# A change to a kernel

A Trainium2 kernel in raw Bass. Each change is traced through the code before it is run; then its result is given, and at the end why.

## The inputs

From the reference program:

~~~python
kernel_name = 'mk_xattn_ffn_d4_seqx_r8_860b36'
~~~

The reference program's inputs, by name, type and shape:

~~~text
x: float32 [16, 64, 256]
ctx_2048: float32 [16, 64, 256]
mask_BxSxS2_ff0: float32 [16, 64, 64]
L0_ffn_w1: float32 [1024, 256]
L0_ffn_w2: float32 [256, 1024]
L1_ffn_gate_w: float32 [256, 8]
L1_ffn_w_gate: float32 [8, 256, 176]
L1_ffn_w_up: float32 [8, 256, 176]
L1_ffn_w_down: float32 [8, 176, 256]
L1_ffn_sw_gate: float32 [256, 352]
L1_ffn_sw_up: float32 [256, 352]
L1_ffn_sw_down: float32 [352, 256]
L2_xattn_gamma: float32 []
L2_ffn_router_w: float32 [256, 32]
L2_ffn_router_bias: float32 [32]
L2_ffn_w_gate: float32 [32, 256, 128]
L2_ffn_w_up: float32 [32, 256, 128]
L2_ffn_w_down: float32 [32, 128, 256]
L2_ffn_sw_gate: float32 [256, 256]
L2_ffn_sw_up: float32 [256, 256]
L2_ffn_sw_down: float32 [256, 256]
L3_xattn_wq: float32 [256, 256]
L3_xattn_bq: float32 [256]
L3_xattn_wk: float32 [256, 256]
L3_xattn_bk: float32 [256]
L3_xattn_wv: float32 [256, 256]
L3_xattn_bv: float32 [256]
L3_xattn_wo: float32 [256, 256]
L3_xattn_bo: float32 [256]
L3_ffn_gate_w: float32 [16, 256]
L3_ffn_sgate_w: float32 [1, 256]
L3_ffn_w13: float32 [16, 352, 256]
L3_ffn_w2: float32 [16, 256, 176]
L3_ffn_shared_gate_up_w: float32 [1408, 256]
L3_ffn_shared_down_w: float32 [256, 704]
~~~

## The kernel

This version passes the check below. Parts that the changes do not touch are left out, as marked.

~~~python
import numpy as np
from contextlib import ExitStack
import concourse.bass as bass
from concourse import mybir
F32 = mybir.dt.float32
F32R = mybir.dt.float32r
BF16 = mybir.dt.bfloat16
ALU = mybir.AluOpType
ACT = mybir.ActivationFunctionType
AX = mybir.AxisListType
P = 128
B, S, D = 16, 64, 256
T = B * S
NI = T // P
NK = D // P
HEADS, CH = 8, 8
# ... lines 17 to 19 left out
class Link:
    def __init__(self, eng, sem):
        self.eng, self.sem, self.count = eng, sem, 0
    def __call__(self, instruction):
        self.count += 1
        instruction.then_inc(self.sem, 1)
        self.eng.wait_ge(self.sem, self.count)
class Stage:
    def __init__(self, nc, ctx, name):
        self.nc, self.ctx, self.name = nc, ctx, name
    def sb(self, name, shape, dt=F32):
        return self.ctx.enter_context(self.nc.sbuf_tensor(f"{self.name}_{name}", shape, dt))
    def ps(self, name, shape=(P, 512)):
        return self.ctx.enter_context(self.nc.psum_tensor(f"{self.name}_{name}", list(shape), F32))
    def sem(self, name):
        handle = self.nc.alloc_semaphore(f"{self.name}_{name}")
        Stage.held.append(handle)
        return handle
    held = []
    @staticmethod
    def recycle(nc):
        nc.all_engine_barrier()
        nc.clear_and_free_semaphores(Stage.held)
        nc.all_engine_barrier()
        Stage.held = []
class Step:
    def __init__(self, g, r, n):
        self.g, self.r, self.n = g, r, n
    def __add__(self, by):
        return Step(self.g, self.r + by, self.n)
def lin(b, times, plus):
    return b.g * (b.n * times) + (b.r * times + plus) if isinstance(b, Step) else times * b + plus
def half(b):
    return b.g * (b.n // 2) + b.r // 2 if isinstance(b, Step) else b // 2
def slot(b, n):
    return (b.r if isinstance(b, Step) else b) % n
def uses(b, n):
    return b.g * (b.n // n) + b.r // n if isinstance(b, Step) else b // n
def wait(eng, sem, b, times, plus):
    value = lin(b, times, plus)
    if isinstance(b, Step) or value > 0:
        eng.wait_ge(sem, value)
def bc(ap, *dims):
    return bass.AP(ap.tensor, ap.offset, [list(ap.ap[0])] + [list(d) for d in dims])
class Norm:
    def __init__(self, st, x, xn):
        self.nc, self.x, self.xn = st.nc, x, xn
        self.stats = st.sb("ln_stats", [P, NI, 6])
        self.mv = st.sb("ln_mv", [P, NI, 2])
        self.var = st.sb("ln_var", [P, NI])
        self.root = st.sb("ln_root", [P, NI])
        self.tmp = st.sb("ln_tmp", [P, NI])
        self.var_ready = st.sem("ln_var_ready")
        self.root_ready = st.sem("ln_root_ready")
        self.xn_ready = st.sem("ln_xn_ready")
    def scalar(self, act):
        act.wait_ge(self.var_ready, 1)
        self.nc.scalar.activation(self.root[:], self.var[:], ACT.Sqrt).then_inc(self.root_ready, 1)
    def vector(self, dve, link):
# ... lines 79 to 85 left out
        v.tensor_scalar(self.var[:], self.mv[:, :, 1], LN_EPS, None, ALU.add).then_inc(self.var_ready, 1)
        dve.wait_ge(self.root_ready, 1)
# ... lines 88 to 92 left out
        for i in range(NI):
            v.tensor_scalar(self.xn[:, i, :], self.x[:, i, :], self.mv[:, i, 0:1], self.root[:, i:i + 1],
                            ALU.subtract, ALU.mult).then_inc(self.xn_ready, 1)
        dve.wait_ge(self.xn_ready, NI)
class Parts:
    def __init__(self, st, tag, dram, copies):
        self.nc, self.dram, self.copies = st.nc, dram, copies
        self.part = st.sb(f"{tag}_part", [P, 3, NI, D], BF16)
        self.rest = st.sb(f"{tag}_rest", [P, NI, D])
        self.hi_ready = st.sem(f"{tag}_hi_ready")
        self.rest_ready = st.sem(f"{tag}_rest_ready")
        self.mid_ready = st.sem(f"{tag}_mid_ready")
# ... lines 105 to 126 stand in the diff
            self.nc.vector.tensor_tensor(self.part[:, 2, t, :], self.rest[:, t, :], self.part[:, 1, t, :],
                                         ALU.subtract).then_inc(self.lo_ready, 1)
    def sync(self, sp):
        row = HEADS * CH * D
        n_blocks = len(self.copies)
        ready = [(self.hi_ready, 2), (self.mid_ready, 2), (self.lo_ready, 2)]
        count = 0
        for part in range(3):
            sp.wait_ge(*ready[part])
            for block in [n for n, p in enumerate(self.copies) if p == part]:
                for b2 in range(2):
                    dst = bass.AP(self.dram.tensor, self.dram.offset + (b2 * n_blocks + block) * row,
                                  [[D, HEADS * CH], [2 * n_blocks * row, NI], [1, D]])
                    sp.dma_start(dst, self.part[64 * b2:64 * b2 + 64, part, :, :]).then_inc(self.stored, 16)
                    count += 16
# ... lines 142 to 237 stand in the diff
    row = CH * HEADS * D
    outer = ExitStack()
    st = Stage(nc, outer, f"o{layer}")
    q = [st.sb(f"q{n}", [P, HEADS, D], BF16) for n in range(NB)]
    k = [st.sb(f"k{n}", [P, HEADS, D], BF16) for n in range(NB)]
    v = [st.sb(f"v{n}", [P, NK, HEADS, 32]) for n in range(NB)]
    loaded = [st.sem(f"loaded{n}") for n in range(NB)]
    k_zeroed = st.sem("k_zeroed")
    k_cleared = st.sem("k_cleared")
    q_cleared = st.sem("q_cleared")
    def load_q(sp, at, n):
        src = m.q_parts[bass.ds(at, 1), :, :]
        src = bass.AP(src.tensor, src.offset, [[0, 3], [HEADS * D, 3 * CH], [1, HEADS * D]])
        sp.dma_start(q[n][0:ROWS, :, :], src).then_inc(loaded[n], 16)
    def load_k(sp, at, n):
        src = m.k_dram_of(layer)[bass.ds(at, 1), :, :]
        src = bass.AP(src.tensor, src.offset, [[row, 3], [HEADS * D, 3 * CH], [1, HEADS * D]])
        sp.dma_start(k[n][0:ROWS, :, :], src).then_inc(loaded[n], 16)
# ... lines 256 to 284 stand in the diff
                    else:
# ... lines 286 to 313 stand in the diff
        p_max = [st.ps(f"p_max{n}") for n in range(2)]
        p_sc = [st.ps(f"p_sc{n}", [P, 2, 512]) for n in range(2)]
        p_out = st.ps("p_out")
        p_misc = st.ps("p_misc")
        neg_loaded = [st.sem(f"neg_loaded{n}") for n in range(2)]
# ... lines 319 to 328 stand in the diff
        pv_done = st.sem("pv_done")
        out_copied = st.sem("out_copied")
# ... lines 331 to 337 stand in the diff
            def _(sp):
                def load_neg(b):
                    n = slot(b, NB)
                    wait(sp, neg_done, b, 1, 1)
                    for part in range(3):
                        sp.dma_start(q[n][MAX_AT + part:MAX_AT + part + 1, :, :].rearrange("a h (t m) -> a (h t) m", m=P),
                                     neg[slot(b, 2)][:, part, :]).then_inc(neg_loaded[slot(b, 2)], 16)
# ... lines 345 to 347 left out
                with sp.Fori(0, LOOPS) as g:
                    for r in range(NB):
# ... lines 350 to 355 left out
                        if with_max:
                            sp.dma_start(q[n][MAX_AT:MAX_AT + 3, :, :],
                                         q[n][MAX_AT + 3:MAX_AT + 6, :, :]).then_inc(loaded[n], 16)
# ... lines 359 to 365 left out
            def _(pe):
                def max_scores(b, h):
                    if h == 0:
                        n = slot(b, NB)
                        u = uses(b, NB)
                        pe.wait_ge(loaded[n], u * 64 + 48)
                    wait(pe, max_taken, b, HEADS, h - 1)
                    for t in range(NK):
                        last = nc.tensor.matmul(p_max[h % 2][:, t * D:(t + 1) * D],
                                                q[slot(b, NB)][:, h, t * P:(t + 1) * P],
                                                k[slot(b, NB)][:, h, :], start=True, stop=True)
# ... lines 377 to 383 stand in the diff
                                        m.ident[:]).then_inc(turned, 1)
                def scores(b, pair):
                    if pair == 0:
                        if with_max:
                            pe.wait_ge(neg_loaded[slot(b, 2)], uses(b, 2) * 48 + 48)
                        else:
                            pe.wait_ge(loaded[slot(b, NB)], uses(b, NB) * 48 + 48)
                    wait(pe, exp_done, b, PAIRS, pair - 1)
# ... lines 392 to 397 left out
                def weigh(b, quarter):
                    odd, t = quarter // 2, quarter % 2
                    if quarter == 0:
                        wait(pe, exp_done, b, PAIRS, PAIRS)
                        wait(pe, out_copied, b, 1, 1)
                    for j in range(4):
                        h = 2 * j + odd
                        last = nc.tensor.matmul(p_out[32 * j:32 * j + 32, 0:D],
                                                v[slot(b, NB)][:, t, h, :],
                                                probs[slot(b, 2)][:, h, t, :],
                                                start=(quarter == 0), stop=(quarter == 3))
                    if quarter == 3:
                        last.then_inc(pv_done, 1)
                def place(b, part):
# ... lines 412 to 420 stand in the diff
                                                m.select[:, b2, part, :], out[b2][:],
                                                start=(b2 == 0), stop=(b2 == 1), skip_group_check=True)
# ... lines 423 to 462 stand in the diff
                    for b in range(2):
                        for h in range(HEADS):
                            max_scores(b, h)
                        turn_maxima(b)
                step(0, True, None, None)
                step(1, True, 0, None)
# ... lines 469 to 478 left out
            def _(act):
                def exps(b):
                    for pair in range(PAIRS):
                        wait(act, scored, b, PAIRS, pair + 1)
                        if pair == 0:
                            wait(act, pv_done, b, 1, 0)
                        nc.scalar.activation(
                            probs[slot(b, 2)][:, 2 * pair:2 * pair + 2, :, :].rearrange("p h t d -> p h (t d)"),
                            p_sc[pair % 2][:], ACT.Exp, scale=scale).then_inc(exp_done, 1)
                def copy_out(b):
# ... lines 489 to 502 stand in the diff
                copy_out(B - 1)
            @block.vector
            def _(dve):
                def take_max(b, h):
                    wait(dve, max_scored, b, HEADS, h + 1)
                    if h == 0:
                        wait(dve, turned, b, 1, -1)
# ... lines 510 to 557 stand in the diff
                    step(b, False, b - 2)
                add_tile(B - 1)
    outer.close()
class Mixture:
    def __init__(self, experts, top, hidden, shared):
        self.experts, self.top, self.hidden = experts, top, hidden
        self.shared_tiles = -(-shared // P)
        self.routed_tiles = experts * hidden // P
        self.tiles = self.shared_tiles + self.routed_tiles
        assert experts * hidden % P == 0 and self.tiles % 2 == 0
# ... lines 568 to 570 left out
        at = (t - self.shared_tiles) * P
# ... lines 572 to 582 left out
        last = nc.vector.max(eight[:, i, :], padded[:, i, :])
# ... lines 584 to 587 left out
        last = nc.vector.match_replace(picked[:, i, :], eight[:, i, :], padded[:, i, :], PAD)
    link(last)
def mixture(nc, m, a, layer):
# ... lines 591 to 594 left out
    with ExitStack() as outer:
        st = Stage(nc, outer, f"f{layer}")
        x_hi = st.sb("x_hi", [P, NK, T], F32R)
        x_lo = st.sb("x_lo", [P, NK, T], F32R)
        with ExitStack() as ctx:
            st = Stage(nc, ctx, f"r{layer}")
            norm = Norm(st, m.x, m.xn)
            x_t = st.sb("x_t", [P, NK, T])
            router = st.sb("router", [P, NK, n_logits])
            scores = st.sb("scores", [P, NI, E1])
# ... lines 605 to 608 left out
            total = st.sb("total", [P, NI])
# ... lines 610 to 613 left out
            chain = st.sem("chain")
            loaded = st.sem("loaded")
            turned = st.sem("turned")
# ... lines 617 to 634 left out
            with nc.Block() as block:
                @block.sync
                def _(sp):
                    sp.dma_start(router[:], a[f"router{layer}"]).then_inc(loaded, 16)
                    if layer == 2:
                        src = a["router_bias"]
                        sp.dma_start(bias[:], bass.AP(src.tensor, src.offset, [[0, P], [1, E]])).then_inc(loaded, 16)
                    sp.wait_ge(coef_t_ready, 2)
                    sp.dma_start(m.coef[0:E1, :], coef_t[:]).then_inc(stored, 16)
                    sp.wait_ge(stored, 16)
# ... lines 645 to 687 left out
                def _(dve):
# ... lines 689 to 719 left out
                    else:
# ... lines 721 to 737 left out
                        for q in range(4):
                            part = ranked[:].rearrange("p i (g q) -> p i g q", q=4)[:, :, :, q]
# ... lines 740 to 753 left out
        with ExitStack() as ctx:
# ... lines 755 to 789 left out
            with nc.Block() as block:
                @block.sync
                def _(sp):
                    coef_count = [0, 0]
                    for t in range(NT):
# ... lines 795 to 797 left out
                        for p0, p1, e in mx.rows(t):
                            src = m.coef[e:e + 1, :]
# ... lines 800 to 851 left out
                def _(act):
# ... lines 853 to 863 left out
                    def high(t, c):
                        wait(act, hid_done, t, 2, c + 1)
                        nc.scalar.activation(hid_hi[slot(t, 2)][c][:], hid[c][:], ACT.Copy).then_inc(hid_hi_done, 1)
# ... lines 867 to 895 left out
                    def weigh(t, c):
                        if c == 0:
                            pool.wait_ge(coef_loaded[slot(t, 2)], uses(t, 2) * 32 + 32)
                        wait(pool, gated_done, t, 2, c + 1)
                        nc.gpsimd.tensor_tensor(hid[c][:], gated[c][:], coef[slot(t, 2)][:, c * 512:(c + 1) * 512],
                                                ALU.mult).then_inc(hid_done, 1)
# ... lines 902 to 947 left out
    turned = st.sem("turned")
# ... lines 949 to 970 left out
    def scalar(act):
        for i in range(NI):
            act.wait_ge(turned, i + 1)
            if i >= 2:
                act.wait_ge(product, i - 1)
            nc.scalar.activation(turned_sb[i % 2][:], p_t[i % 2][:], ACT.Copy).then_inc(copied, 1)
    def vector(dve):
        for i in range(NI):
            dve.wait_ge(product, i + 1)
            emit(i, p_y[i % 2][:, 0:n_out]).then_inc(emitted, 1)
    return tensor, scalar, vector
def round_clip(nc, link, out, tmp, src, factor, low, high, last_inc=None):
# ... lines 983 to 1004 left out
        root = st0.sb("root", [P, NI])
# ... lines 1006 to 1026 left out
            sums = st.sb("sums", [P, 2])
            ones = st.sb("ones", [P, P])
# ... lines 1029 to 1036 left out
            chain = st.sem("chain")
# ... lines 1038 to 1044 left out
            turned = st.sem("turned")
# ... lines 1046 to 1052 left out
                def _(sp):
                    for n in range(2):
                        sp.dma_start(raw[n][:], a[f"ternary{n}"]).then_inc(loaded[n], 16)
                @block.gpsimd
                def _(pool):
                    nc.gpsimd.memset(ones[:], 1.0).then_inc(ones_set, 1)
# ... lines 1059 to 1144 left out
            chain = st.sem("chain")
# ... lines 1146 to 1153 left out
                def _(pe):
                    tensor(pe, lambda i: (hq_ready, i + 1))
                @block.scalar
                def _(act):
                    act.wait_ge(to_root[0], 1)
                    nc.scalar.activation(root[:], root_in[:], ACT.Sqrt).then_inc(to_root[1], 1)
                    scalar(act)
                @block.vector
                def _(dve):
                    link = Link(dve, chain)
                    activation_scale(link, root_in, to_root, dve, INNER, 1)
                    for i in range(NI):
                        round_clip(nc, link, hq[:, i, :], tmp[i % 2][:], h[:, i, :], factor[:, i:i + 1],
                                   -128.0, 127.0, hq_ready)
                    vector(dve)
XH, XC, L = 16, 16, 64
# ... lines 1170 to 1173 left out
def quantized_attention(nc, m, a):
    with ExitStack() as outer:
# ... lines 1176 to 1187 left out
        with ExitStack() as ctx:
# ... lines 1189 to 1204 left out
            chain = st.sem("chain")
# ... lines 1206 to 1209 left out
            turned = st.sem("turned")
# ... lines 1211 to 1217 left out
            with nc.Block() as block:
                @block.sync
                def _(sp):
# ... lines 1221 to 1226 left out
                    for n, name in enumerate(("xq_b", "xo_b", "xv_b")):
                        src = a[name]
# ... lines 1229 to 1238 left out
                    for n in range(2):
                        src = m.scales[n:n + 1, :]
# ... lines 1241 to 1244 left out
                def _(pool):
                    nc.gpsimd.memset(v_pairs[:], 0.0).then_inc(zeroed, 1)
                    pool.wait_ge(zeroed, 1)
                    for odd in range(2):
                        nc.gpsimd.memset(v_pairs[64 * odd:64 * odd + 64, :, :, 2 * XC + odd], 1.0).then_inc(zeroed, 1)
# ... lines 1250 to 1289 left out
                def _(dve):
# ... lines 1291 to 1310 left out
                    for pair in range(B // 2):
                        dve.wait_ge(v_done, pair + 1)
                        for odd in range(2):
                            part = slice(64 * odd, 64 * odd + 64)
                            src = p_v[pair % 2][part, :].rearrange("p (b q s c) -> p b q s c", b=2, s=2, c=XC)
# ... lines 1316 to 1323 left out
        with ExitStack() as ctx:
            st = Stage(nc, ctx, "c2")
            norm = Norm(st, m.x, m.xn)
            tmp = st.sb("tmp", [P, NI, D])
            chain = st.sem("chain")
# ... lines 1329 to 1338 left out
                def _(pe):
                    tensor(pe, lambda i: (xq_ready, i + 1))
                @block.scalar
                def _(act):
                    norm.scalar(act)
                    scalar(act)
# ... lines 1345 to 1355 left out
        with ExitStack() as ctx:
# ... lines 1357 to 1361 left out
            inv = [st.sb(f"inv{n}", [P, 8, 2]) for n in range(2)]
# ... lines 1363 to 1378 left out
            with nc.Block() as block:
                @block.tensor
                def _(pe):
                    def scores(i):
# ... lines 1383 to 1398 left out
                    def weigh(i):
# ... lines 1400 to 1423 left out
                def _(act):
# ... lines 1425 to 1431 left out
                    def copy_p(i):
                        for n in range(2):
# ... lines 1434 to 1436 left out
                            nc.scalar.activation(probs_t[i % 2][:, 4 * n:4 * n + 4, :],
                                                 p_p[2 * (i % 2) + n][:].rearrange("p (h t) -> p h t", h=4),
                                                 ACT.Copy).then_inc(p_copied, 1)
# ... lines 1440 to 1446 left out
                def _(dve):
                    v = nc.vector
                    def soften(i):
# ... lines 1450 to 1455 left out
                        for k in range(NK):
                            v.scalar_tensor_tensor(s[n][:, 8 * k:8 * k + 8, :],
                                                   p_s[:, k, :].rearrange("p (h l) -> p h l", h=8), XC ** -0.5,
                                                   m_b, ALU.mult, ALU.add).then_inc(masked, 1)
# ... lines 1460 to 1463 left out
                        v.tensor_tensor(s[n][:], s[n][:], bass.AP(t.tensor, t.offset, [list(t.ap[0]), [1, XH], [0, L]]),
                                        ALU.subtract).then_inc(shifted, 1)
                    def divide(i):
# ... lines 1467 to 1469 left out
                        v.reciprocal(r[:], y[:, :, 2 * XC:PAIR]).then_inc(inverted, 1)
# ... lines 1471 to 1482 left out
        with ExitStack() as ctx:
# ... lines 1484 to 1486 left out
            chain = st.sem("chain")
            oq_ready = st.sem("oq_ready")
            scaled = st.sem("scaled")
            def emit(i, y):
                nc.vector.scalar_tensor_tensor(y_sb[:, i, :], y, deq[:, i:i + 1], w_s[1][:],
                                               ALU.mult, ALU.mult).then_inc(scaled, 1)
                nc.vector.wait_ge(scaled, 2 * i + 1)
                nc.vector.tensor_tensor(y_sb[:, i, :], y_sb[:, i, :], bias[1][:], ALU.add).then_inc(scaled, 1)
# ... lines 1495 to 1499 left out
                def _(pe):
                    tensor(pe, lambda i: (oq_ready, i + 1))
                @block.scalar
                def _(act):
                    scalar(act)
                @block.vector
                def _(dve):
                    link = Link(dve, chain)
                    link(nc.vector.tensor_reduce(largest[:], o[:], axis=AX.X, op=ALU.max, apply_absolute_value=True))
                    token_scale(nc, link, largest[:], deq[:], factor[:])
                    for i in range(NI):
                        round_clip(nc, link, xq[:, i, :], tmp[:, i, :], o[:, i, :], factor[:, i:i + 1],
                                   -127.0, 127.0, oq_ready)
                    vector(dve)
class Memory:
    def k_dram_of(self, layer):
        return self.k_unit if layer == 1 else self.k_plain
def program(nc, a, out, stages):
    with ExitStack() as ctx:
        st = Stage(nc, ctx, "all")
        m = Memory()
        m.x = st.sb("x", [P, NI, D])
# ... lines 1522 to 1528 stand in the diff
        m.k_plain = nc.dram_tensor("k_plain", [B, len(K_COPIES), row], BF16).ap()
        m.k_unit = nc.dram_tensor("k_unit", [B, len(K_COPIES), row], BF16).ap()
# ... lines 1531 to 1538 stand in the diff
                attention(nc, m, a, layer)
            elif kind == "xattn":
                quantized_attention(nc, m, a)
            elif layer == 0:
                ternary_feed_forward(nc, m, a)
            else:
# ... lines 1545 to 1550 left out
            def _(sp):
                sp.dma_start(out, m.x[:]).then_inc(stored, 16)
                sp.wait_ge(stored, 16)
# ... lines 1554 to 1566 left out
    return w.reshape(NK, P, -1).transpose(1, 0, 2)
def layout(inputs):
    f = np.float32
    I = {n: np.asarray(v) for n, v in inputs.items()}
    x, ctx = np.asarray(inputs["x"]), np.asarray(inputs["ctx_2048"])
    arrays = {"x": tokens_in(x), "ctx": tokens_in(ctx)}
# ... lines 1573 to 1579 stand in the diff
        v[:, :, :, h, h % 2:16:2] = c4[:, h].transpose(0, 3, 2, 1)
        v[:, :, :, h, 16 + h % 2:32:2] = 1.0
    arrays["v"] = v.reshape(B, P, NK * HEADS * 32)
    select = np.zeros((P, 2, 2, P), f)
    for j in range(4):
        for c in range(CH):
# ... lines 1586 to 1617 left out
STAGES = [("xattn", 0), ("ffn", 0), ("xattn", 1), ("ffn", 1), ("xattn", 2), ("ffn", 2), ("xattn", 3), ("ffn", 3)]
def kernel(**inputs):
# ... lines 1620 to 1622 left out
    arrays = layout(inputs)
# ... lines 1624 to 1629 left out
~~~

## The check

Each version is built for the chip and then run in the instruction-level simulator with its race detector on. The run must end, and the outputs must be finite and agree with the reference within bounds. A version can fail by a data race, a semaphore race, a deadlock, NaN or inf, wrong values, a read of memory that it has not written, or a refusal by the build. The simulator fills memory that was never written with NaN and refuses most reads of bytes that still belong to an earlier tile.

## Change 1, to the kernel above

~~~diff
--- before.py
+++ after.py
@@ -105,22 +105,24 @@
         self.lo_ready = st.sem(f"{tag}_lo_ready")
         self.stored = st.sem(f"{tag}_stored")
     HALF = NI // 2
-    def scalar(self, act, src, src_ready):
+    def high(self, act, src, src_ready=None, count=0):
         for n in range(2):
             t = slice(n * self.HALF, (n + 1) * self.HALF)
             if src_ready is not None:
-                act.wait_ge(src_ready[0], src_ready[1])
+                act.wait_ge(src_ready, count * (n + 1) // 2)
             self.nc.scalar.activation(self.part[:, 0, t, :], src[:, t, :], ACT.Copy).then_inc(self.hi_ready, 1)
+    def mid(self, act):
         for n in range(2):
             t = slice(n * self.HALF, (n + 1) * self.HALF)
             act.wait_ge(self.rest_ready, n + 1)
             self.nc.scalar.activation(self.part[:, 1, t, :], self.rest[:, t, :], ACT.Copy).then_inc(self.mid_ready, 1)
-    def vector(self, dve, src):
+    def take_high(self, dve, src):
         for n in range(2):
             t = slice(n * self.HALF, (n + 1) * self.HALF)
             dve.wait_ge(self.hi_ready, n + 1)
             self.nc.vector.tensor_tensor(self.rest[:, t, :], src[:, t, :], self.part[:, 0, t, :],
                                          ALU.subtract).then_inc(self.rest_ready, 1)
+    def take_mid(self, dve):
         for n in range(2):
             t = slice(n * self.HALF, (n + 1) * self.HALF)
             dve.wait_ge(self.mid_ready, n + 1)
@@ -142,96 +144,70 @@
         sp.wait_ge(self.stored, count)
 class HeadNorm:
     EPS2 = 1e-24
-    def __init__(self, st, tag, src, out, same_head):
-        self.nc, self.src, self.out, self.same_head = st.nc, src, out, same_head
+    def __init__(self, st, tag, src, out, m):
+        self.nc, self.src, self.out, self.m = st.nc, src, out, m
         self.square = st.sb(f"{tag}_square", [P, NI, D])
-        self.length = st.sb(f"{tag}_length", [P, NI, D])
-        self.total = [st.ps(f"{tag}_total{n}") for n in range(4)]
+        self.length = st.sb(f"{tag}_length", [P, D])
+        self.inverse = st.sb(f"{tag}_inverse", [P, D])
+        self.total = st.ps(f"{tag}_total")
+        self.spread = [st.ps(f"{tag}_spread{n}") for n in range(2)]
         self.square_ready = st.sem(f"{tag}_square_ready")
         self.total_ready = st.sem(f"{tag}_total_ready")
         self.clamped = st.sem(f"{tag}_clamped")
         self.root_ready = st.sem(f"{tag}_root_ready")
         self.inverse_ready = st.sem(f"{tag}_inverse_ready")
+        self.spread_ready = st.sem(f"{tag}_spread_ready")
         self.out_ready = st.sem(f"{tag}_out_ready")
-    def vector(self, dve):
-        v = self.nc.vector
+    def squares(self, engine):
         for n in range(4):
             t = slice(2 * n, 2 * n + 2)
-            v.tensor_tensor(self.square[:, t, :], self.src[:, t, :], self.src[:, t, :],
-                            ALU.mult).then_inc(self.square_ready, 1)
+            engine.tensor_tensor(self.square[:, t, :], self.src[:, t, :], self.src[:, t, :],
+                                 ALU.mult).then_inc(self.square_ready, 1)
+    def gather(self, pe):
+        for i in range(NI):
+            pe.wait_ge(self.square_ready, i // 2 + 1)
+            last = self.nc.tensor.matmul(self.total[:, 0:D], self.m.gather[:, P - 16 * (i + 1):2 * P - 16 * (i + 1)],
+                                         self.square[:, i, :], start=(i == 0), stop=(i == NI - 1))
+        last.then_inc(self.total_ready, 1)
+    def clamp(self, dve):
+        dve.wait_ge(self.total_ready, 1)
+        self.nc.vector.tensor_scalar(self.length[:], self.total[:, 0:D], self.EPS2, None,
+                                     ALU.max).then_inc(self.clamped, 1)
+    def root(self, act):
+        act.wait_ge(self.clamped, 1)
+        self.nc.scalar.activation(self.length[:], self.length[:], ACT.Sqrt).then_inc(self.root_ready, 1)
+    def invert(self, dve):
+        dve.wait_ge(self.root_ready, 1)
+        self.nc.vector.reciprocal(self.inverse[:], self.length[:]).then_inc(self.inverse_ready, 1)
+    def spread_out(self, pe):
+        pe.wait_ge(self.inverse_ready, 1)
+        for i in range(NI):
+            n = i // 2
+            if i % 2 == 0 and n >= 2:
+                pe.wait_ge(self.out_ready, n - 1)
+            last = self.nc.tensor.matmul(self.spread[n % 2][:, i % 2 * D:i % 2 * D + D], self.m.spread[:, i, :],
+                                         self.inverse[:], start=True, stop=True)
+            if i % 2 == 1:
+                last.then_inc(self.spread_ready, 1)
+    def scale(self, dve):
         for n in range(4):
             t = slice(2 * n, 2 * n + 2)
-            dve.wait_ge(self.total_ready, n + 1)
-            v.tensor_scalar(self.length[:, t, :], self.total[n][:].rearrange("p (i d) -> p i d", i=2),
-                            self.EPS2, None, ALU.max).then_inc(self.clamped, 1)
-        for n in range(4):
-            t = slice(2 * n, 2 * n + 2)
-            dve.wait_ge(self.root_ready, n + 1)
-            v.reciprocal(self.square[:, t, :], self.length[:, t, :]).then_inc(self.inverse_ready, 1)
-        for n in range(4):
-            t = slice(2 * n, 2 * n + 2)
-            dve.wait_ge(self.inverse_ready, n + 1)
-            v.tensor_tensor(self.out[:, t, :], self.src[:, t, :], self.square[:, t, :],
-                            ALU.mult).then_inc(self.out_ready, 1)
-    def tensor(self, pe):
-        for n in range(4):
-            pe.wait_ge(self.square_ready, n + 1)
-            self.nc.tensor.matmul(self.total[n][:], self.same_head[:],
-                                  self.square[:, 2 * n:2 * n + 2, :].rearrange("p i d -> p (i d)"),
-                                  start=True, stop=True).then_inc(self.total_ready, 1)
-    def scalar(self, act):
-        for n in range(4):
-            t = slice(2 * n, 2 * n + 2)
-            act.wait_ge(self.clamped, n + 1)
-            self.nc.scalar.activation(self.length[:, t, :], self.length[:, t, :],
-                                      ACT.Sqrt).then_inc(self.root_ready, 1)
+            dve.wait_ge(self.spread_ready, n + 1)
+            self.nc.vector.tensor_tensor(self.out[:, t, :], self.src[:, t, :],
+                                         self.spread[n % 2][:].rearrange("p (i d) -> p i d", i=2),
+                                         ALU.mult).then_inc(self.out_ready, 1)
 K_COPIES = [0, 1, 2, 0, 1]
 Q_COPIES = [0, 1, 2]
 ROWS = 9 * CH
 MAX_AT = 96
-def prepare(nc, m, a):
-    with ExitStack() as ctx:
-        st = Stage(nc, ctx, "prep")
-        ctx_t = st.sb("ctx", [P, NI, D])
-        ctx_n = st.sb("ctxn", [P, NI, D])
-        loaded = st.sem("loaded")
-        ctx_loaded = st.sem("ctx_loaded")
-        plain = Parts(st, "kp", m.k_plain, K_COPIES)
-        unit = Parts(st, "ku", m.k_unit, K_COPIES)
-        hn = HeadNorm(st, "kn", ctx_t, ctx_n, m.same_head)
-        with nc.Block() as block:
-            @block.sync
-            def _(sp):
-                sp.dma_start(ctx_t[:], a["ctx"]).then_inc(ctx_loaded, 16)
-                sp.dma_start(m.x[:], a["x"]).then_inc(loaded, 16)
-                sp.dma_start(m.same_head[:], a["same_head"]).then_inc(loaded, 16)
-                sp.dma_start(m.ident[:], a["ident"]).then_inc(loaded, 16)
-                sp.dma_start(m.select[:], a["select"]).then_inc(loaded, 16)
-                sp.dma_start(m.gamma[:], bass.AP(a["gamma"].tensor, 0, [[0, P], [1, 1]])).then_inc(loaded, 16)
-                plain.sync(sp)
-                unit.sync(sp)
-                sp.wait_ge(loaded, 5 * 16)
-            @block.scalar
-            def _(act):
-                act.wait_ge(ctx_loaded, 16)
-                plain.scalar(act, ctx_t, None)
-                hn.scalar(act)
-                unit.scalar(act, ctx_n, (hn.out_ready, 4))
-            @block.vector
-            def _(dve):
-                dve.wait_ge(ctx_loaded, 16)
-                plain.vector(dve, ctx_t)
-                hn.vector(dve)
-                unit.vector(dve, ctx_n)
-                dve.wait_ge(loaded, 5 * 16)
-                nc.vector.tensor_copy(m.ident_bf[:], m.ident[:])
-            @block.tensor
-            def _(pe):
-                pe.wait_ge(loaded, 5 * 16)
-                hn.tensor(pe)
+STEP_ORDER = "0m1mpqwm2xm3ymzmmmt"
+def load_inputs(sp, m, a):
+    sp.dma_start(m.x[:], a["x"]).then_inc(m.x_loaded, 16)
+    sp.dma_start(m.ident[:], a["ident"]).then_inc(m.constants_loaded, 16)
+    sp.dma_start(m.select[:], a["select"]).then_inc(m.constants_loaded, 16)
+    sp.dma_start(m.gamma[:], bass.AP(a["gamma"].tensor, 0, [[0, P], [1, 1]])).then_inc(m.constants_loaded, 16)
 def attention(nc, m, a, layer):
     with_max = layer != 1
-    max_rows = MAX_AT if with_max else P
     scale = 5.0 if layer == 1 else CH ** -0.5
     NB = 4
     PAIRS = HEADS // 2
@@ -256,29 +232,59 @@
     def load_v(sp, at, n):
         sp.dma_start(v[n][:].rearrange("p k h c -> p (k h c)"),
                      a["v"][bass.ds(at, 1), :, :].rearrange("b p c -> p (b c)")).then_inc(loaded[n], 16)
+    def clear_q(engine):
+        for n in range(NB):
+            engine.memset(q[n][64:P, :, :], 0.0).then_inc(q_cleared, 1)
     with ExitStack() as ctx:
         st = Stage(nc, ctx, f"q{layer}")
         norm = Norm(st, m.x, m.xn)
         parts = Parts(st, "q", m.q_parts, Q_COPIES)
         chain = st.sem("chain")
-        hn = HeadNorm(st, "qn", m.xn, m.xn, m.same_head) if layer == 1 else None
+        new_keys = layer < 2
+        if new_keys:
+            keys = st.sb("keys", [P, NI, D])
+            keys_loaded = st.sem("keys_loaded")
+            key_parts = Parts(st, "k", m.k_dram_of(layer), K_COPIES)
+        if layer == 1:
+            masks_loaded = st.sem("masks_loaded")
+            m.gather = st.sb("gather", [P, 2 * P])
+            m.spread = st.sb("spread", [P, NI, P])
+            unit_q = HeadNorm(st, "qn", m.xn, m.xn, m)
+            unit_k = HeadNorm(st, "kn", keys, keys, m)
         with nc.Block() as block:
             @block.sync
             def _(sp):
+                if layer == 0:
+                    load_inputs(sp, m, a)
+                if new_keys:
+                    sp.dma_start(keys[:], a["ctx"]).then_inc(keys_loaded, 16)
+                if layer == 1:
+                    sp.dma_start(m.gather[:], a["gather"]).then_inc(masks_loaded, 16)
+                    sp.dma_start(m.spread[:], a["spread"]).then_inc(masks_loaded, 16)
+                for n in range(NB):
+                    load_v(sp, n, n)
+                if new_keys:
+                    key_parts.sync(sp)
                 for n in range(NB):
                     sp.wait_ge(k_cleared, n + 1)
                     load_k(sp, n, n)
-                    load_v(sp, n, n)
                 parts.sync(sp)
                 sp.wait_ge(q_cleared, NB)
                 for n in range(NB):
                     load_q(sp, n, n)
-                    sp.wait_ge(loaded[n], 48)
+                if layer == 0:
+                    sp.wait_ge(m.constants_loaded, 3 * 16)
             @block.gpsimd
             def _(pool):
                 for n in range(NB):
                     nc.gpsimd.memset(k[n][64:P, :, :], 0.0).then_inc(k_zeroed, 1)
+                if layer == 2:
+                    clear_q(nc.gpsimd)
+                    pool.wait_ge(q_cleared, NB)
                 pool.wait_ge(k_zeroed, NB)
+                if layer == 1:
+                    pool.wait_ge(keys_loaded, 16)
+                    unit_k.squares(nc.gpsimd)
                 for n in range(NB):
                     if with_max:
                         nc.gpsimd.memset(k[n][MAX_AT:MAX_AT + 3, :, :], 1.0).then_inc(k_cleared, 1)
@@ -286,28 +292,69 @@
                         pool.sem_inc(k_cleared, 1)
             @block.scalar
             def _(act):
-                norm.scalar(act)
-                if hn:
-                    hn.scalar(act)
-                parts.scalar(act, m.xn, (hn.out_ready, 4) if hn else (norm.xn_ready, NI))
+                if layer == 0:
+                    act.wait_ge(keys_loaded, 16)
+                    key_parts.high(act, keys)
+                    norm.scalar(act)
+                    key_parts.mid(act)
+                else:
+                    norm.scalar(act)
+                if layer == 1:
+                    unit_k.root(act)
+                    unit_q.root(act)
+                    key_parts.high(act, keys, unit_k.out_ready, 4)
+                    key_parts.mid(act)
+                    parts.high(act, m.xn, unit_q.out_ready, 4)
+                else:
+                    parts.high(act, m.xn, norm.xn_ready, NI)
+                parts.mid(act)
             @block.vector
             def _(dve):
-                for n in range(NB):
-                    nc.vector.memset(q[n][64:P, :, :], 0.0).then_inc(q_cleared, 1)
-                norm.vector(dve, Link(dve, chain))
-                if hn:
-                    hn.vector(dve)
-                parts.vector(dve, m.xn)
+                link = Link(dve, chain)
+                if layer == 0:
+                    clear_q(nc.vector)
+                if layer == 0:
+                    dve.wait_ge(m.x_loaded, 16)
+                norm.vector(dve, link)
+                if layer == 0:
+                    key_parts.take_high(dve, keys)
+                    parts.take_high(dve, m.xn)
+                    key_parts.take_mid(dve)
+                elif layer == 1:
+                    unit_q.squares(nc.vector)
+                    clear_q(nc.vector)
+                    unit_k.clamp(dve)
+                    unit_k.invert(dve)
+                    unit_k.scale(dve)
+                    unit_q.clamp(dve)
+                    unit_q.invert(dve)
+                    key_parts.take_high(dve, keys)
+                    unit_q.scale(dve)
+                    key_parts.take_mid(dve)
+                    parts.take_high(dve, m.xn)
+                else:
+                    parts.take_high(dve, m.xn)
+                parts.take_mid(dve)
+                if layer == 0:
+                    dve.wait_ge(m.constants_loaded, 3 * 16)
+                    nc.vector.tensor_copy(m.ident_bf[:], m.ident[:])
             @block.tensor
             def _(pe):
-                if hn:
-                    hn.tensor(pe)
+                if layer == 1:
+                    pe.wait_ge(masks_loaded, 32)
+                    unit_k.gather(pe)
+                    unit_k.spread_out(pe)
+                    unit_q.gather(pe)
+                    unit_q.spread_out(pe)
     with ExitStack() as ctx:
         st = Stage(nc, ctx, f"a{layer}")
         probs = [st.sb(f"probs{n}", [P, HEADS, NK, D]) for n in range(2)]
         maxes = [st.sb(f"maxes{n}", [P, HEADS * NK]) for n in range(2)]
         neg = [st.sb(f"neg{n}", [HEADS * NK, 3, P], BF16) for n in range(2)]
-        rest = st.sb("rest", [HEADS * NK, 2, P])
+        max_t = st.sb("max_t", [HEADS * NK, P])
+        rest = st.sb("rest", [HEADS * NK, P])
+        ones = st.sb("ones", [HEADS * NK, P])
+        ones_ready = st.sem("ones_ready")
         out = [st.sb(f"out{n}", [P, D]) for n in range(2)]
         inv = st.sb("inv", [P, D])
         prod = st.sb("prod", [P, D])
@@ -319,10 +366,10 @@
         max_scored = st.sem("max_scored")
         max_taken = st.sem("max_taken")
         turned = st.sem("turned")
+        max_copied = st.sem("max_copied")
         neg_hi = st.sem("neg_hi")
         neg_r1 = st.sem("neg_r1")
         neg_mid = st.sem("neg_mid")
-        neg_r2 = st.sem("neg_r2")
         neg_done = st.sem("neg_done")
         scored = st.sem("scored")
         exp_done = st.sem("exp_done")
@@ -331,7 +378,7 @@
         placed = st.sem("placed")
         added = st.sem("added")
         inv_done = st.sem("inv_done")
-        prod_done = st.sem("prod_done")
+        divided = st.sem("divided")
         LOOPS = B // NB - 1
         with nc.Block() as block:
             @block.sync
@@ -377,7 +424,7 @@
                     last.then_inc(max_scored, 1)
                 def turn_maxima(b):
                     wait(pe, max_taken, b, HEADS, HEADS)
-                    wait(pe, neg_done, b, 1, 0)
+                    wait(pe, max_copied, b, 1, 0)
                     if slot(b, 2) == 1 and (isinstance(b, Step) or b > 1):
                         pe.wait_ge(added, half(b))
                     nc.tensor.transpose(p_misc[0:HEADS * NK, 0:P], maxes[slot(b, 2)][:],
@@ -412,9 +459,9 @@
                     wait(pe, out_copied, b, 1, 2)
                     if with_max:
                         if isinstance(b, Step) or b + 4 < B:
-                            wait(pe, neg_done, b, 1, 4)
+                            wait(pe, max_copied, b, 1, 4)
                         else:
-                            pe.wait_ge(neg_done, B)
+                            pe.wait_ge(max_copied, B)
                     pe.wait_ge(added, half(b) + 1)
                     for b2 in range(2):
                         last = nc.tensor.matmul(p_misc[:, part * D:(part + 1) * D],
@@ -423,40 +470,21 @@
                     if part == 1:
                         last.then_inc(placed, 1)
                 def step(b, has_next, before, placing):
-                    maxima = [] if not (with_max and has_next) else list(range(HEADS))
-                    def one_maximum():
-                        if maxima:
-                            max_scores(b + 2, maxima.pop(0))
-                    def sums(quarter):
-                        if before is not None:
-                            weigh(before, quarter)
-                    one_maximum()
-                    scores(b, 0)
-                    one_maximum()
-                    for part in range(2):
-                        if placing is not None and slot(placing, 2) == 1:
-                            place(placing, part)
-                            one_maximum()
-                    scores(b, 1)
-                    one_maximum()
-                    sums(0)
-                    one_maximum()
-                    scores(b, 2)
-                    one_maximum()
-                    sums(1)
-                    one_maximum()
-                    scores(b, 3)
-                    one_maximum()
-                    if maxima:
-                        sums(2)
-                        one_maximum()
-                    elif not (with_max and has_next):
-                        sums(2)
-                    if with_max and has_next:
-                        turn_maxima(b + 2)
-                        if placing is not None and slot(placing, 2) == 1:
-                            sums(2)
-                    sums(3)
+                    maxima = iter(range(HEADS))
+                    for what in STEP_ORDER:
+                        if what == "m":
+                            if with_max and has_next:
+                                max_scores(b + 2, next(maxima))
+                        elif what == "t":
+                            if with_max and has_next:
+                                turn_maxima(b + 2)
+                        elif what in "pq":
+                            if placing is not None and slot(placing, 2) == 1:
+                                place(placing, "pq".index(what))
+                        elif what in "0123":
+                            scores(b, int(what))
+                        elif before is not None:
+                            weigh(before, "wxyz".index(what))
                 pe.sem_inc(pv_done, 1)
                 pe.sem_inc(placed, 1)
                 if with_max:
@@ -489,14 +517,24 @@
                     wait(act, pv_done, b, 1, 2)
                     act.wait_ge(placed, half(b) + 1)
                     nc.scalar.activation(out[slot(b, 2)][:], p_out[:, 0:D], ACT.Copy).then_inc(out_copied, 1)
+                def copy_max(b):
+                    if with_max:
+                        wait(act, turned, b, 1, 1)
+                        wait(act, neg_done, b, 1, 0)
+                        nc.scalar.activation(max_t[:], p_misc[0:HEADS * NK, 0:P], ACT.Copy).then_inc(max_copied, 1)
                 act.sem_inc(out_copied, 1)
+                copy_max(0)
+                copy_max(1)
                 exps(0)
+                copy_max(2)
                 exps(1)
                 copy_out(0)
+                copy_max(3)
                 with act.Fori(0, LOOPS) as g:
                     for r in range(2, NB + 2):
                         exps(Step(g, r, NB))
                         copy_out(Step(g, r - 1, NB))
+                        copy_max(Step(g, r + 2, NB))
                 for b in range(B - NB + 2, B):
                     exps(b)
                     copy_out(b - 1)
@@ -510,48 +548,68 @@
                     nc.vector.tensor_reduce(maxes[slot(b, 2)][:, NK * h:NK * h + NK],
                                             p_max[h % 2][:].rearrange("p (t d) -> p t d", t=NK),
                                             axis=AX.X, op=ALU.max, negate=True).then_inc(max_taken, 1)
-                def split_max(b):
-                    s = slot(b, 2)
-                    wait(dve, turned, b, 1, 1)
-                    if isinstance(b, Step) or b > 1:
-                        dve.wait_ge(neg_loaded[s], uses(b, 2) * 48)
-                    t = p_misc[0:HEADS * NK, 0:P]
-                    nc.vector.tensor_copy(neg[s][:, 0, :], t).then_inc(neg_hi, 1)
-                    wait(dve, neg_hi, b, 1, 1)
-                    nc.vector.tensor_tensor(rest[:, 0, :], t, neg[s][:, 0, :], ALU.subtract).then_inc(neg_r1, 1)
-                    wait(dve, neg_r1, b, 1, 1)
-                    nc.vector.tensor_copy(neg[s][:, 1, :], rest[:, 0, :]).then_inc(neg_mid, 1)
-                    wait(dve, neg_mid, b, 1, 1)
-                    nc.vector.tensor_tensor(neg[s][:, 2, :], rest[:, 0, :], neg[s][:, 1, :],
-                                            ALU.subtract).then_inc(neg_done, 1)
-                def add_tile(b):
+                def divide(b):
                     i = half(b)
                     dve.wait_ge(placed, i + 2)
                     nc.vector.reciprocal(inv[:], p_misc[:, D:2 * D]).then_inc(inv_done, 1)
                     dve.wait_ge(inv_done, i + 1)
                     dve.wait_ge(added, i + 1)
-                    nc.vector.tensor_tensor(prod[:], p_misc[:, 0:D], inv[:], ALU.mult).then_inc(prod_done, 1)
-                    dve.wait_ge(prod_done, i + 1)
-                    x_i = m.x[:, bass.ds(i, 1), :].rearrange("p a d -> p (a d)")
                     gain = m.gamma[:, 0:1] if layer == 2 else 1.0
-                    nc.vector.scalar_tensor_tensor(x_i, prod[:], gain, x_i, ALU.mult, ALU.add).then_inc(added, 1)
+                    nc.vector.scalar_tensor_tensor(prod[:], p_misc[:, 0:D], gain, inv[:],
+                                                   ALU.mult, ALU.mult).then_inc(divided, 1)
                 def step(b, has_next, placing):
                     for h in range(HEADS):
                         if with_max and has_next:
                             take_max(b + 2, h)
-                        if h == 4 and placing is not None and slot(placing, 2) == 1:
-                            add_tile(placing)
-                    if with_max and has_next:
-                        split_max(b + 2)
-                dve.sem_inc(added, 1)
+                        if h == 1 and placing is not None and slot(placing, 2) == 1:
+                            divide(placing)
+                dve.sem_inc(divided, 1)
                 if with_max:
                     for b in range(2):
                         for h in range(HEADS):
                             take_max(b, h)
-                        split_max(b)
                 step(0, True, None)
                 step(1, True, None)
                 with dve.Fori(0, LOOPS) as g:
+                    for r in range(2, NB + 2):
+                        step(Step(g, r, NB), True, Step(g, r - 2, NB))
+                for b in range(B - NB + 2, B):
+                    step(b, False, b - 2)
+                divide(B - 1)
+            @block.gpsimd
+            def _(pool):
+                tt = nc.gpsimd.tensor_tensor
+                def split_max(b):
+                    s = slot(b, 2)
+                    wait(pool, max_copied, b, 1, 1)
+                    if isinstance(b, Step) or b > 1:
+                        pool.wait_ge(neg_loaded[s], uses(b, 2) * 48)
+                    tt(neg[s][:, 0, :], max_t[:], ones[:], ALU.mult).then_inc(neg_hi, 1)
+                    wait(pool, neg_hi, b, 1, 1)
+                    tt(rest[:], max_t[:], neg[s][:, 0, :], ALU.subtract).then_inc(neg_r1, 1)
+                    wait(pool, neg_r1, b, 1, 1)
+                    tt(neg[s][:, 1, :], rest[:], ones[:], ALU.mult).then_inc(neg_mid, 1)
+                    wait(pool, neg_mid, b, 1, 1)
+                    tt(neg[s][:, 2, :], rest[:], neg[s][:, 1, :], ALU.subtract).then_inc(neg_done, 1)
+                def add_tile(b):
+                    i = half(b)
+                    pool.wait_ge(divided, i + 2)
+                    x_i = m.x[:, bass.ds(i, 1), :].rearrange("p a d -> p (a d)")
+                    tt(x_i, x_i, prod[:], ALU.add).then_inc(added, 1)
+                def step(b, has_next, placing):
+                    if placing is not None and slot(placing, 2) == 1:
+                        add_tile(placing)
+                    if with_max and has_next:
+                        split_max(b + 2)
+                pool.sem_inc(added, 1)
+                if with_max:
+                    nc.gpsimd.memset(ones[:], 1.0).then_inc(ones_ready, 1)
+                    pool.wait_ge(ones_ready, 1)
+                    split_max(0)
+                    split_max(1)
+                step(0, True, None)
+                step(1, True, None)
+                with pool.Fori(0, LOOPS) as g:
                     for r in range(2, NB + 2):
                         step(Step(g, r, NB), True, Step(g, r - 2, NB))
                 for b in range(B - NB + 2, B):
@@ -1522,7 +1580,6 @@
         m.xn = st.sb("xn", [P, NI, D])
         m.ident = st.sb("ident", [P, P])
         m.ident_bf = st.sb("ident_bf", [P, P], BF16)
-        m.same_head = st.sb("same_head", [P, P])
         m.select = st.sb("select", [P, 2, 2, P])
         m.gamma = st.sb("gamma", [P, 1])
         row = CH * HEADS * D
@@ -1531,8 +1588,19 @@
         m.q_parts = nc.dram_tensor("q_parts", [B, len(Q_COPIES), row], BF16).ap()
         m.coef = nc.dram_tensor("coef", [max(mx.experts for mx in MIXTURES.values()) + 1, T], F32).ap()
         m.scales = nc.dram_tensor("scales", [2, D], F32).ap()
+        m.x_loaded = st.sem("x_loaded")
+        m.constants_loaded = st.sem("constants_loaded")
         Stage.held = []
-        prepare(nc, m, a)
+        if stages[0] != STAGES[0]:
+            with nc.Block() as block:
+                @block.sync
+                def _(sp):
+                    load_inputs(sp, m, a)
+                    sp.wait_ge(m.x_loaded, 16)
+                @block.vector
+                def _(dve):
+                    dve.wait_ge(m.constants_loaded, 48)
+                    nc.vector.tensor_copy(m.ident_bf[:], m.ident[:])
         for stage in stages:
             kind, layer = stage
             if kind == "xattn" and layer < 3:
@@ -1573,7 +1641,14 @@
     arrays["gamma"] = np.asarray(inputs["L2_xattn_gamma"]).reshape(1)
     arrays["ident"] = np.eye(P, dtype=f)
     p = np.arange(P)
-    arrays["same_head"] = ((p[:, None] // 64 == p[None] // 64) & (p[:, None] % HEADS == p[None] % HEADS)).astype(f)
+    of_token = p // 64 * 8 + p % HEADS
+    gather = np.zeros((P, 2 * P), f)
+    gather[p, P - 16 + of_token] = 1.0
+    arrays["gather"] = gather
+    spread = np.zeros((P, NI, P), f)
+    for i in range(NI):
+        spread[16 * i + of_token, i, p] = 1.0
+    arrays["spread"] = spread
     v = np.zeros((B, P, NK, HEADS, 32), f)
     c4 = ctx.reshape(B, HEADS, CH, NK, P)
     for h in range(HEADS):
~~~

### Trace

1. Hunks in order.
 - `Parts`: `scalar`/`vector` split into `high`, `mid`, `take_high`, `take_mid`; waits become `count * (n + 1) // 2`.
 - `HeadNorm`: one PSUM `total`, two `spread`, small `length`/`inverse`, matmuls with `gather` and `spread`, new `spread_ready`.
 - `prepare` removed; `STEP_ORDER` and `load_inputs` added; `max_rows` removed.
 - Attention setup: `keys`, `key_parts`, masks, `clear_q` on DVE or Pool; `load_v` first; `sp.wait_ge(loaded[n], 48)` dropped.
 - Main block: `max_t`, `ones`, `max_copied`, `divided`; PE order from a string; `copy_max` on ACT; `divide` on DVE; `split_max` and `add_tile` on Pool.
 - `program` and `layout`: global semaphores, fallback block, mask arrays.

2. Split waits in `high`. With `xn_ready`, 8: values 4 and 8, tiles 0-3 and 0-7. With `out_ready`, 4: values 2 and 4, each increment covering two tiles, so again tiles 0-3 and 0-7. `take_high` waits `hi_ready` n+1. `take_mid` reads `rest` written by DVE itself; order runs `rest_ready`, ACT `mid`, `mid_ready`. Closed.

3. HeadNorm masks. `gather[p, 112 + of_token]` is 1 and the window starts at 112-16i, so the output row is 16i+of_token: 0..15 for i=0, 112..127 for i=7 (window 0:128). The first matmul has `start`, the others accumulate, and every row of `total[:, 0:D]` is written. `spread[16i+of_token, i, p]` reads the same row back. `of_token = p // 64 * 8 + p % 8` separates the same groups as the old `same_head`. Values agree.

4. PSUM in `spread_out`. Two `start=True` matmuls land in the halves of one bank. The second clears the bits, not the data (the Trainium skill's PSUM page), and nothing accumulates afterwards. At n=2 the PE waits `out_ready` 1, at n=3 2, so the previous reader of each bank is finished. `spread_ready` is attached to the second matmul, and matmuls complete in order. Layer 1 uses 2×(1+2)=6 banks; the main block still uses 2+4+1+1=8.

5. Layer 1 cycles in the setup? DVE: norm, q squares, clear, k clamp/invert/scale, q clamp/invert, key `take_high`, q scale, key `take_mid`, q parts. ACT: norm root, k root, q root, key high, key mid, q high, q mid. PE: k gather, k spread, q gather, q spread. Pool makes the k squares after `keys_loaded`. Key high needs k `out_ready`, set before q clamp; key `take_high` needs key high, which also needs the two roots. Every wait points backwards. In-place scaling of `keys` follows Pool's squares through `square_ready`, PE and `spread_ready`; its DMA is ordered by the same chain.

6. Layer 0 cycles? ACT: key high, norm root, key mid, q high, q mid. DVE: clear, norm, key `take_high`, q `take_high`, key `take_mid`, q `take_mid`, `ident_bf` copy. Key mid needs key `take_high`; q high needs `xn_ready`, already issued. SP blocks in `key_parts.sync` only after issuing x, constants, keys and v. DVE reads x after `x_loaded` 16 and `ident` after `constants_loaded` 48. No cycle.

7. Dropped wait on `loaded[n]`. Initial v, k and q DMAs add 48. PE waits `u * 64 + 48` or `uses * 48 + 48`, so 48 on first use, the full total of all three; a partial value cannot pass. Both `load_k` and `load_q` follow `stored` waits on their DRAM sources. `load_neg` touches rows 96-98 while `load_q` writes 0-71. Lines 350-355 and 359-365, which hold the reload waits, are left out. Setup buffers reused by the main block were drained by `sp.wait_ge(self.stored, count)`. Semaphores `x_loaded` and `constants_loaded` are allocated before `Stage.held = []`, hence not cleared.

8. `STEP_ORDER`. Its m count is 1+1+1+1+1+3=8, matching `iter(range(HEADS))`; digits, w-z, p and q occur once each. `weigh` quarters stay in order 0..3, so `start` and `stop` remain right.

9. Who uses `p_misc`? Step 3: `place(1)` waits `max_copied` 5 (copies 0..4), `added` 1, `out_copied` 3. `divide(1)` reads after `placed` 2. `turn_maxima(5)` waits `added` 2, which Pool raises after `divided` 2. So ACT's `copy_max(5)`, after `turned` 6, cannot meet DVE's reads in that bank. Even turn 6 in step 4 inherits the order from turn 5. Middle, step 7: `place(5)` waits `max_copied` 9 and `added` 3; turn 9 waits `added` 4. Last: `place(13)` and `place(15)` wait `max_copied` 16; `copy_max` runs 0..3, then Step r+2 up to 4*2+7=15, 16 in all. No bank conflict found.

10. Can DVE and PE block each other at `h == 1`? In step 3 DVE performs `take_max(5, 0)`, `take_max(5, 1)`, then waits `placed`. PE issues exactly two maxima before p and q, so both are available and `place` needs no later maximum. The next maximum, h=2, waits `max_taken` 41, met by the first. Closed by "0m1mpq".

11. ACT order. Before `exps(3)` come `copy_out(1)` and `copy_max(4)`. `copy_out(1)` needs `pv_done` 3, from `weigh(1)` in step 2. `copy_max(4)` needs `turned` 5 from the end of step 2 and `neg_done` 4 from split 3. None needs `exps(3)`. `copy_out(2)` wants `placed` 2, raised in step 3 before scores pair 2. In the last loop trip `copy_max(15)` follows `exps(13)` and `copy_out(12)`; turn 15 ends step 13. Same order.

12. Pool. Step 3: `add_tile(1)`, then `split_max(5)`; the tile needs only place and divide. `max_t` is overwritten after `neg_done` b; `rest` is protected by the same chain. `neg[s]` waits 48 per earlier use. Each read after write inside the split has its own wait, as the GPSIMD page requires between cores. Operands are all SBUF, PSUM being read by ACT first, so Pool's PSUM ban is respected. bf16 outputs through `tensor_tensor` by ones reproduce a rounding copy.

13. `divide`. `inv` is reused after `placed` i+2, which PE gives only after `added` i+1, hence after the old division. `prod` waits `added` i+1. One PSUM tensor input plus SBUF `inv` is legal on DVE. `gain` is applied before inv, giving the same product. Pool adds to x row i; final counts are `placed` 9, `divided` 9, consumed by tile 7.

14. Removed names. `same_head`, `neg_r2`, `prod_done` have no printed reader left. `max_rows` has none printed either; lines 392 to 397 are left out, and the printed `max_scores` uses all rows. Memory: q/k/v 40960, shared about 19200, parts 2×20480, keys 8192, masks 5120, two HeadNorms 20480, about 135 KB, well below the limit.

15. Weighing: no fault was found. The riskiest new access is ACT's read of `p_misc` beside DVE's division in the same bank; `pe.wait_ge(added, half(b))` before the transpose and the `max_copied` wait in `place` close it. Remaining risk sits in the omitted SP loop. The forecast is a pass.

Verdict before the run: it passes the check (chance of passing: 83 in 100).

### Result

The version passed the check.

## Why change 1 passed

A near version failed with a data race:

~~~text
RaceCondition: Serialization hazard (Pool instruction with Q7 core 0 writing SBUF partitions 96-111 then Pool instruction with Q7 core 2 writing SBUF partitions 96-111): the earlier instruction is Pool instruction #167 and engine Pool is only synchronized with Pool instructions through #163 when the current instruction issues; two Q7 cores both reading, or both writing, the same 16 SBUF partitions at the same time can corrupt data and hang the Pool engine (seen on trn2 hardware). Make the Pool engine wait for the earlier instruction's completion before it issues the current one.
Earlier instruction:
[cut]
~~~

From that version to this one:

~~~diff
--- before.py
+++ after.py
@@ -279,4 +279,7 @@
                 for n in range(NB):
                     nc.gpsimd.memset(k[n][64:P, :, :], 0.0).then_inc(k_zeroed, 1)
+                if layer == 2:
+                    clear_q(nc.gpsimd)
+                    pool.wait_ge(q_cleared, NB)
                 pool.wait_ge(k_zeroed, NB)
                 if layer == 1:
@@ -288,6 +291,4 @@
                     else:
                         pool.sem_inc(k_cleared, 1)
-                if layer == 2:
-                    clear_q(nc.gpsimd)
             @block.scalar
             def _(act):
~~~

The easiest place to break is the layer-2 setup on Pool. `clear_q(nc.gpsimd)` writes `q[n][64:P, :, :]`, start partition 64, so core 2 covers partitions 96-111. The memset of `k[n][MAX_AT:MAX_AT + 3, :, :]` starts at 96, so core 0 covers 96-98, within that same group of 16.

In this version the `k` and `q` memsets from 64 share one core map. Then `pool.wait_ge(q_cleared, NB)` and `pool.wait_ge(k_zeroed, NB)` finish all eight before the first memset at 96.

The near version called `clear_q` after the four memsets at 96, with no wait between. Its message names an earlier core 0 write and a later core 2 write on 96-111. Pool is synchronized through #163. Instruction #167 is likely the fourth memset at 96, and the current instruction likely the first `q` memset. The buffers differ, and no wait or drain orders the two writes.

The deciding rule comes from the message: two cores must not both write one group of 16 partitions at once. The message does not state how cores are counted, but its cores 0 and 2 on partitions 96-111 fit a count from each operand's start, 96 and 64. The Trainium skill's GPSIMD page adds that consecutive Pool instructions are no barrier between cores. In the main block the printed Pool operands all start at partition 0.

On a chip. No chip run of this version is shown, and a pass in the simulator leaves that open.

The trace in hindsight. The forecast was right. The recounted values hold: eight `m` in `STEP_ORDER`, `max_taken` 41, `max_copied` 16, `divided` 9, and 6 then 8 banks.

The gap is in coverage. Step 12 applies the rule between Q7 cores only to reads after writes inside `split_max`. No step compares start partitions 64 and 96 in the layer-2 setup, where the near version failed. Step 15 therefore named the `p_misc` bank as the riskiest access.

Steps 7 and 15 leave the omitted SP loop open; the pass settles that doubt for the simulator only.

To carry over. When a change adds or moves Pool memsets beside Pool writes with another start partition, map cores from each operand's start, and require a completion wait or an explicit drain wherever two cores write the same 16 partitions within one Block, even in different buffers.
